# A change to a kernel

A Trainium2 kernel in raw Bass. Each change is traced through the code before it is run; then its result is given, and at the end why.

## The inputs

From the reference program:

~~~python
kernel_name = 'mk_conv_preact_d1_conv_nchw128_225164'
_drawn_inputs = setup_inputs
def setup_inputs(seed: int = 0):
    np.random.seed(seed)
    _w = jnp.asarray
    def _rec_inputs():
        import jax
        import jax.numpy as jnp
        _gk = jax.random.key(seed)
        x = -0.0002091 + 1 * jax.random.normal(jax.random.fold_in(_gk, 1), (64, 128, 56, 56), jnp.float32)
        return x
    x = _rec_inputs()
    def _L0_conv_setup():
        import jax, jax.numpy as jnp
        import numpy as np
        BN_EPS = 1e-05
        def binary_activation(x):
            out_fwd = jnp.sign(x)
            m1 = (x < -1.0).astype(x.dtype)
            m2 = (x < 0.0).astype(x.dtype)
            m3 = (x < 1.0).astype(x.dtype)
            out1 = -1.0 * m1 + (x * x + 2.0 * x) * (1.0 - m1)
            out2 = out1 * m2 + (-x * x + 2.0 * x) * (1.0 - m2)
            out3 = out2 * m3 + 1.0 * (1.0 - m3)
            return jax.lax.stop_gradient(out_fwd - out3) + out3
        def binary_conv3x3(x, w, stride=1):
            scale = jax.lax.stop_gradient(jnp.mean(jnp.abs(w), axis=(1, 2, 3), keepdims=True))
            bw_no_grad = jax.lax.stop_gradient(scale * jnp.sign(w))
            cw = jnp.clip(w, -1.0, 1.0)
            bw = bw_no_grad - jax.lax.stop_gradient(cw) + cw
            return jax.lax.conv_general_dilated(x, bw, window_strides=(stride, stride), padding=[(1, 1), (1, 1)], dimension_numbers=('NCHW', 'OIHW', 'NCHW'))
        def batchnorm_inference(y, gamma, beta, mean, var):
            inv = gamma * jax.lax.rsqrt(var + BN_EPS)
            return y * inv[None, :, None, None] + (beta - mean * inv)[None, :, None, None]
        key = jax.random.key(seed)
        k1, k2, k3 = jax.random.split(key, 3)
        N, Cin, Cout, H, W = (64, 128, 128, 56, 56)
        x = jax.random.normal(k1, (N, Cin, H, W), dtype=jnp.float32)
        weight = jax.random.normal(k2, (Cout, Cin, 3, 3), dtype=jnp.float32) * 0.1
        gamma = jnp.ones((Cout,), dtype=jnp.float32)
        beta = jnp.zeros((Cout,), dtype=jnp.float32)
        bn_mean = jnp.zeros((Cout,), dtype=jnp.float32)
        bn_var = jax.random.uniform(k3, (Cout,), dtype=jnp.float32)
        return {'x': x, 'weight': weight, 'gamma': gamma, 'beta': beta, 'bn_mean': bn_mean, 'bn_var': bn_var}
    _L0_conv_all = _L0_conv_setup()
    _L0_conv_in = {k: v for k, v in _L0_conv_all.items() if k in ('weight', 'gamma', 'beta', 'bn_mean', 'bn_var', )}
    del _L0_conv_all
    return {
        "x": x,
        "L0_conv_weight": _L0_conv_in["weight"],
        "L0_conv_gamma": _L0_conv_in["gamma"],
        "L0_conv_beta": _L0_conv_in["beta"],
        "L0_conv_bn_mean": _L0_conv_in["bn_mean"],
        "L0_conv_bn_var": _L0_conv_in["bn_var"],
    }
def setup_inputs(seed=0):
    import zlib
    import numpy as np
    out = dict(_drawn_inputs(seed))
    spreads = {'L0_conv_gamma': (1.0, 0.2), 'L0_conv_beta': (0.0, 0.513), 'L0_conv_bn_mean': (0.0, 0.328)}
    factors = {}
    for name, (base, spread) in spreads.items():
        noise = np.random.default_rng([zlib.crc32(name.encode()), seed]).standard_normal(out[name].shape)
        drawn = base * np.exp(spread * noise) if base else spread * noise
        out[name] = jnp.asarray(drawn.astype(out[name].dtype))
    for name, factor in factors.items():
        out[name] = (out[name] * factor).astype(out[name].dtype)
    return out
~~~

## The kernel

This version passes the check below.

~~~python
from contextlib import ExitStack
import concourse.bass as bass
from concourse import mybir
F32 = mybir.dt.float32
F32R = mybir.dt.float32r
BF16 = mybir.dt.bfloat16
FP16 = mybir.dt.float16
FP8 = mybir.dt.float8e4
ALU = mybir.AluOpType
ACT = mybir.ActivationFunctionType
AX_X = mybir.AxisListType.X
GN_EPS = 1e-5
BN_EPS = 1e-5
GROUPS = 32
B = 3072.0
def gn_binary_conv_kernel(nc: bass.Bass, x: bass.AP, weight: bass.AP, gamma: bass.AP, beta: bass.AP,
                          bn_mean: bass.AP, bn_var: bass.AP, out: bass.AP):
    N, C, H, W = x.shape
    O, _, KH, KW = weight.shape
    assert C == 128 and O == 128 and KH == 3 and KW == 3 and H % 8 == 0 and N % 2 == 0
    CG = C // GROUPS
    HW = H * W
    TAPS = KH * KW
    TERMS = C * TAPS
    assert 2 * TERMS < B and TERMS * (B + 1) < 2 ** 24
    UNIT = 2.0 ** -20
    TICK = 2.0 ** -24
    assert TERMS < 2048 and B * UNIT / TICK < 65504
    P = N // 2
    NB = 6
    ROWS = 8
    CHUNK = ROWS * W
    CHUNKS = H // ROWS
    GR = [(0, 4), (4, 7)]
    G = len(GR)
    PKR = [(0, 28), (28, 56)]
    PKN = len(PKR)
    PIECE = 448
    DPIECES = HW // PIECE
    TUP = 2 * DPIECES
    JP = 2
    JN = HW // JP
    WP = W + 2
    TURNS = 4
    assert CHUNKS == 7 and CHUNK <= 512 and DPIECES * PIECE == HW and JP * JN == HW
    x_v = x.rearrange("n c h w -> n c (h w)")
    out_v = out.rearrange("n c h w -> n c (h w)")
    w_v = weight.rearrange("o c kh kw -> o (c kh kw)")
    taps = [(ky, kx) for ky in range(KH) for kx in range(KW)]
    def there(n):
        return 0 <= n < P
    with ExitStack() as ctx:
        def sb(name, shape, dt=F32):
            return ctx.enter_context(nc.sbuf_tensor(name, shape, dt))
        def psum(name, shape, dt=F32):
            return ctx.enter_context(nc.psum_tensor(name, shape, dt))
        def sem(name):
            return ctx.enter_context(nc.semaphore(name))
        xt = [sb(f"xt{i}", [C, 2, HW]) for i in range(NB)]
        s = sb("s", [C, 2, H, W], FP8)
        pk = [sb(f"pk{i}", [C, H + 2, WP], F32R) for i in range(2)]
        bot = sb("bot", [O, HW], FP16)
        junk = sb("junk", [C, HW], FP8)
        tuples = [sb(f"tuples{i}", [C, TUP, 3]) for i in range(2)]
        chan = [sb(f"chan{i}", [C, 2, 3]) for i in range(2)]
        spread = sb("spread", [C, 2, CG, 3])
        group = [sb(f"group{i}", [C, 2, 2]) for i in range(2)]
        vare = sb("vare", [C, 2])
        rstd = sb("rstd", [C, 2])
        xscale = sb("xscale", [C, 2])
        mr = sb("mr", [C, 2])
        xbias = sb("xbias", [C, 2])
        ident = sb("ident", [C, C], BF16)
        negb = sb("negb", [C, C], FP16)
        same = sb("same", [C, GROUPS, CG])
        place = sb("place", [C, CG])
        halfneg = sb("halfneg", [C, 2])
        gneps = sb("gneps", [C, 2])
        one = sb("one", [C, 2])
        wraw = xt[NB - 1][:, 1, 0:C * TAPS]
        wsign = xt[NB - 1][:, 1, C * TAPS:C * TAPS * 3 // 2].bitcast(BF16).rearrange("o (c t) -> o c t", t=TAPS)
        wT = sb("wT", [C, TAPS, O], F32R)
        wsum = sb("wsum", [O, 1])
        bn = sb("bn", [O, 4])
        bnvare = sb("bnvare", [O, 1])
        bnr = sb("bnr", [O, 1])
        inv = sb("inv", [O, 1])
        minv = sb("minv", [O, 1])
        obias = sb("obias", [O, 2])
        wmean = sb("wmean", [O, 2])
        oscale = [sb(f"oscale{i}", [O, 1]) for i in range(2)]
        conv = psum("conv", [O, CHUNKS, 512])
        small = psum("small", [C, 512])
        x_loaded = [[sem(f"x_loaded{i}_{h}") for h in range(2)] for i in range(NB)]
        stored = [[sem(f"stored{i}_{h}") for h in range(2)] for i in range(NB)]
        w_loaded = sem("w_loaded")
        bn_loaded = sem("bn_loaded")
        pool_step = sem("pool_step")
        ident_ready = sem("ident_ready")
        same_ready = sem("same_ready")
        bn_ready = sem("bn_ready")
        w_signed = sem("w_signed")
        w_turned = sem("w_turned")
        w_ready = sem("w_ready")
        const_ready = sem("const_ready")
        place_ready = sem("place_ready")
        wmean_ready = sem("wmean_ready")
        oscale_ready = sem("oscale_ready")
        act_mean = sem("act_mean")
        act_square = sem("act_square")
        pieces_done = sem("pieces_done")
        chan_ready = sem("chan_ready")
        spread_ready = sem("spread_ready")
        summed = sem("summed")
        group_ready = sem("group_ready")
        vare_ready = sem("vare_ready")
        rstd_ready = sem("rstd_ready")
        mr_ready = sem("mr_ready")
        affine_ready = sem("affine_ready")
        signed = sem("signed")
        scaled = sem("scaled")
        packed = sem("packed")
        sums_done = sem("sums_done")
        bot_ready = sem("bot_ready")
        top_ready = sem("top_ready")
        top_done = sem("top_done")
        bot_done = sem("bot_done")
        block = ctx.enter_context(nc.Block())
        @block.sync
        def _(sp):
            def weights():
                sp.dma_start(wraw, w_v).then_inc(w_loaded, 16)
            def load(n, h):
                b = n % NB
                if n >= NB:
                    sp.wait_ge(stored[b][h], 16 * G * (n // NB))
                elif n == NB - 1 and h == 1:
                    sp.wait_ge(w_signed, 2)
                    sp.wait_ge(w_turned, 1)
                sp.dma_start(xt[b][:, h, :], x_v[2 * n + h]).then_inc(x_loaded[b][h], 16)
            def store_first(n, g):
                lo, hi = GR[g][0] * CHUNK, GR[g][1] * CHUNK
                sp.wait_ge(top_done, G * n + g + 1)
                sp.dma_start(out_v[2 * n, :, lo:hi], xt[n % NB][:, 0, lo:hi]).then_inc(stored[n % NB][0], 16)
            def store_second(n, g):
                lo, hi = GR[g][0] * CHUNK, GR[g][1] * CHUNK
                sp.wait_ge(bot_done, G * n + g + 1)
                sp.dma_start(out_v[2 * n + 1, :, lo:hi], xt[n % NB][:, 1, lo:hi]).then_inc(stored[n % NB][1], 16)
            weights()
            for n in range(NB):
                load(n, 0)
                load(n, 1)
            for n in range(0, P + 2, 2):
                for m in (n, n + 1):
                    if there(m - 1):
                        store_first(m - 1, 1)
                        store_second(m - 1, 1)
                    if there(m):
                        store_first(m, 0)
                        store_second(m, 0)
                for m in (n + NB - 1, n + NB):
                    if NB <= m < P:
                        load(m, 0)
                        load(m, 1)
            for b in range(NB):
                for h in range(2):
                    sp.wait_ge(stored[b][h], 16 * G * ((P - 1 - b) // NB + 1))
        @block.gpsimd
        def _(pool):
            count = [0]
            def chain(ins):
                count[0] += 1
                ins.then_inc(pool_step, 1)
                pool.wait_ge(pool_step, count[0])
            chain(pool.memset(ident[:, :], 0.0))
            pool.affine_select(out=ident[:, :], in_=ident[:, :], compare_op=ALU.not_equal, fill=1.0, base=0,
                               pattern=[[-1, C]], channel_multiplier=1).then_inc(ident_ready, 1)
            chain(pool.memset(same[:, :, :], 1.0))
            chain(pool.affine_select(out=same[:, :, :], in_=same[:, :, :], compare_op=ALU.is_ge, fill=0.0, base=0,
                                     pattern=[[-CG, GROUPS], [0, CG]], channel_multiplier=1))
            pool.affine_select(out=same[:, :, :], in_=same[:, :, :], compare_op=ALU.is_ge, fill=0.0, base=CG - 1,
                               pattern=[[CG, GROUPS], [0, CG]], channel_multiplier=-1).then_inc(same_ready, 1)
            chain(pool.memset(halfneg[:, :], -0.5))
            chain(pool.memset(gneps[:, :], GN_EPS))
            chain(pool.memset(one[:, :], 1.0))
            pool.wait_ge(bn_loaded, 64)
            chain(pool.tensor_scalar(bnvare[:, :], bn[:, 3:4], BN_EPS, None, ALU.add))
            chain(pool.tensor_tensor(bnr[:, :], bnvare[:, :], halfneg[:, 0:1], ALU.pow))
            chain(pool.tensor_tensor(inv[:, :], bnr[:, :], bn[:, 0:1], ALU.mult))
            chain(pool.tensor_tensor(minv[:, :], inv[:, :], bn[:, 2:3], ALU.mult))
            chain(pool.tensor_tensor(obias[:, 0:1], bn[:, 1:2], minv[:, :], ALU.subtract))
            pool.tensor_tensor(obias[:, 1:2], bn[:, 1:2], minv[:, :], ALU.subtract).then_inc(bn_ready, 1)
            pool.wait_ge(bn_ready, 1)
            def parameters(n):
                pool.wait_ge(group_ready, 2 * (n + 1))
                pool.tensor_tensor(vare[:, :], group[n % 2][:, :, 1], gneps[:, :], ALU.add).then_inc(vare_ready, 1)
                pool.wait_ge(vare_ready, n + 1)
                pool.tensor_tensor(rstd[:, :], vare[:, :], halfneg[:, :], ALU.pow).then_inc(rstd_ready, 1)
                pool.wait_ge(rstd_ready, n + 1)
                pool.tensor_tensor(mr[:, :], group[n % 2][:, :, 0], rstd[:, :], ALU.mult).then_inc(mr_ready, 1)
                pool.tensor_tensor(xscale[:, :], rstd[:, :], one[:, :], ALU.add).then_inc(affine_ready, 1)
                pool.wait_ge(mr_ready, n + 1)
                pool.tensor_tensor(xbias[:, :], obias[:, :], mr[:, :], ALU.subtract).then_inc(affine_ready, 1)
                pool.wait_ge(affine_ready, 2 * (n + 1))
            def scale(n, h):
                pool.wait_ge(signed, 2 * n + h + 1)
                for q in range(JP):
                    part = xt[n % NB][:, h, q * JN:(q + 1) * JN]
                    pool.tensor_scalar(part, part, xscale[:, h:h + 1], xbias[:, h:h + 1], ALU.mult, ALU.add)\
                        .then_inc(scaled, 1)
            def spread_out(n):
                if n >= 1:
                    pool.wait_ge(summed, n)
                pool.wait_ge(act_square, n + 1)
                pool.wait_ge(chan_ready, n + 1)
                pool.tensor_tensor(spread[:, :, :, :], chan[n % 2][:, :, :].unsqueeze(2).to_broadcast([C, 2, CG, 3]),
                                   place[:, :].unsqueeze(1).unsqueeze(3).to_broadcast([C, 2, CG, 3]), ALU.mult)\
                    .then_inc(spread_ready, 1)
            pool.wait_ge(place_ready, 1)
            spread_out(0)
            spread_out(1)
            for n in range(P):
                parameters(n)
                scale(n, 0)
                scale(n, 1)
                if there(n + 2):
                    spread_out(n + 2)
        @block.scalar
        def _(act):
            for i, vec in enumerate((gamma, beta, bn_mean, bn_var)):
                act.dma_start(bn[:, i:i + 1], vec.rearrange("(c a) -> c a", a=1)).then_inc(bn_loaded, 16)
            def weights():
                act.wait_ge(w_loaded, 16)
                act.activation(wsign.rearrange("o c t -> o (c t)"), wraw, ACT.Sign).then_inc(w_signed, 1)
                act.activation(wraw, wraw, ACT.Abs, accum_out=wsum[:, :]).then_inc(w_signed, 1)
            def mean(n):
                b = n % NB
                if n >= 2:
                    act.wait_ge(spread_ready, n - 1)
                if n >= 1:
                    act.wait_ge(act_square, n)
                act.wait_ge(x_loaded[b][0], 16 * (n // NB + 1))
                act.activation(junk[:, :], xt[b][:, 0, :], ACT.Copy, saturate=False, scale=1.0 / HW,
                               accum_out=chan[n % 2][:, 0, 1:2]).then_inc(act_mean, 1)
            def squares(n):
                act.wait_ge(act_mean, n + 1)
                act.activation(junk[:, :], xt[n % NB][:, 0, :], ACT.Square, saturate=False, scale=-1.0,
                               bias=chan[n % 2][:, 0, 1:2], accum_out=chan[n % 2][:, 0, 2:3]).then_inc(act_square, 1)
            def sign(n, h):
                act.wait_ge(group_ready, 2 * n + h + 1)
                if n >= 1:
                    act.wait_ge(packed, PKN * n)
                act.activation(s[:, h, :, :].rearrange("c h w -> c (h w)"), xt[n % NB][:, h, :], ACT.Sign, saturate=False, scale=-1.0,
                               bias=group[n % 2][:, h, 0:1]).then_inc(signed, 1)
            def second(n, g):
                lo, hi = GR[g]
                act.wait_ge(sums_done, G * n + g + 1)
                if n >= 1:
                    act.wait_ge(bot_done, G * (n - 1) + g + 1)
                    act.wait_ge(top_ready, G * (n - 1) + g + 1)
                act.activation(bot[:, lo * CHUNK:hi * CHUNK].rearrange("o (q m) -> o q m", q=hi - lo),
                               conv[:, lo:hi, 0:CHUNK], ACT.Copy, scale=TICK / (B * UNIT)).then_inc(bot_ready, 1)
            act.wait_ge(const_ready, 1)
            for n in range(-3, P):
                if n == -3:
                    weights()
                if there(n):
                    second(n, 0)
                if there(n + 2):
                    squares(n + 2)
                if there(n + 3):
                    mean(n + 3)
                if there(n):
                    second(n, 1)
                if there(n + 2):
                    sign(n + 2, 0)
                    sign(n + 2, 1)
        @block.tensor
        def _(pe):
            pe.wait_ge(ident_ready, 1)
            pe.wait_ge(w_signed, 1)
            for t in range(TAPS):
                turned = conv[:, t // TURNS, :].bitcast(BF16)[:, (t % TURNS) * O:(t % TURNS + 1) * O]
                last = pe.transpose(turned, wsign[:, :, t], ident[:, :])
            last.then_inc(w_turned, 1)
            pe.wait_ge(same_ready, 1)
            pe.wait_ge(const_ready, 2)
            def sum_group(n):
                pe.wait_ge(spread_ready, n + 1)
                if n >= 1:
                    pe.wait_ge(group_ready, 2 * n)
                pe.matmul(small[:, 0:2 * CG * 3], same[:, :, :].rearrange("c g k -> c (g k)"),
                          spread[:, :, :, :].rearrange("c i k j -> c (i k j)"), start=True, stop=True)\
                    .then_inc(summed, 1)
            def sums(n, c):
                g = [lo <= c < hi for lo, hi in GR].index(True)
                need = [hi >= min(H, ROWS * (c + 1) + 1) for lo, hi in PKR].index(True) + 1
                pe.wait_ge(packed, PKN * n + need)
                if n >= 1:
                    pe.wait_ge(top_done, G * (n - 1) + g + 1)
                for t in range(TAPS):
                    ky, kx = taps[t]
                    last = pe.matmul(conv[:, c, 0:CHUNK], wT[:, t, :],
                                     pk[n % 2][:, c * ROWS + ky:(c + 1) * ROWS + ky, kx:kx + W],
                                     start=(t == 0), stop=(t == TAPS - 1))
                if c + 1 == GR[g][1]:
                    last.then_inc(sums_done, 1)
            def take_out(n, g):
                pe.wait_ge(bot_ready, G * n + g + 1)
                for c in range(*GR[g]):
                    last = pe.matmul(conv[:, c, 0:CHUNK], negb[:, :], bot[:, c * CHUNK:(c + 1) * CHUNK],
                                     start=False, stop=True, skip_group_check=True)
                last.then_inc(top_ready, 1)
            for n in range(-1, P + 1):
                if n == 0:
                    pe.wait_ge(w_ready, 1)
                if there(n):
                    sums(n, 0)
                if there(n + 1):
                    sum_group(n + 1)
                if there(n):
                    sums(n, 1)
                if there(n - 1):
                    take_out(n - 1, 1)
                if there(n):
                    sums(n, 2)
                    sums(n, 3)
                    sums(n, 4)
                    take_out(n, 0)
                    sums(n, 5)
                    sums(n, 6)
        @block.vector
        def _(dve):
            for b in range(2):
                dve.memset(pk[b][:, 0:1, :].bitcast(F32), 0.0)
                dve.memset(pk[b][:, H + 1:H + 2, :].bitcast(F32), 0.0)
                dve.memset(pk[b][:, 1:H + 1, 0:1].bitcast(F32), 0.0)
                dve.memset(pk[b][:, 1:H + 1, WP - 1:WP].bitcast(F32), 0.0)
                dve.memset(chan[b][:, 0, 0:1], float(HW))
                last = dve.memset(chan[b][:, 1, 0:1], 1.0)
            last.then_inc(const_ready, 1)
            dve.wait_ge(ident_ready, 1)
            dve.tensor_scalar(negb[:, :], ident[:, :], -B * UNIT / TICK, None, ALU.mult).then_inc(const_ready, 1)
            dve.tensor_reduce(place[:, :], ident[:, :].rearrange("c (g k) -> c k g", k=CG), AX_X, ALU.add)\
                .then_inc(place_ready, 1)
            dve.wait_ge(place_ready, 1)
            def weights():
                dve.wait_ge(w_turned, 1)
                for t in range(0, TAPS, TURNS):
                    m = min(TURNS, TAPS - t)
                    last = dve.tensor_scalar(wT[:, t:t + m, :].rearrange("c t o -> c (t o)"),
                                             conv[:, t // TURNS, :].bitcast(BF16)[:, 0:m * O], UNIT, None, ALU.mult)
                last.then_inc(w_ready, 1)
                dve.wait_ge(w_signed, 2)
                for i, step in enumerate((UNIT, TICK)):
                    last = dve.tensor_scalar(wmean[:, i:i + 1], wsum[:, :], -1.0 / (TERMS * step), None, ALU.mult)
                last.then_inc(wmean_ready, 1)
                dve.wait_ge(wmean_ready, 1)
                dve.wait_ge(bn_ready, 1)
                for i in range(2):
                    last = dve.tensor_tensor(oscale[i][:, :], wmean[:, i:i + 1], inv[:, :], ALU.mult)
                last.then_inc(oscale_ready, 1)
                dve.wait_ge(oscale_ready, 1)
            def pieces(n):
                b = n % NB
                dve.wait_ge(x_loaded[b][1], 16 * (n // NB + 1))
                for i in range(DPIECES):
                    last = dve.bn_stats(tuples[n % 2][:, 2 * i:2 * i + 2, :].rearrange("c k j -> c (k j)"),
                                        xt[b][:, 1, i * PIECE:(i + 1) * PIECE])
                last.then_inc(pieces_done, 1)
            def channel_tuples(n):
                dve.wait_ge(pieces_done, n + 1)
                dve.bn_aggr(chan[n % 2][:, 1, 1:3], tuples[n % 2][:, :, :].rearrange("c k j -> c (k j)"))\
                    .then_inc(chan_ready, 1)
            def group_mean(n):
                if n >= 2:
                    dve.wait_ge(signed, 2 * (n - 1))
                    dve.wait_ge(affine_ready, 2 * (n - 1))
                dve.wait_ge(summed, n + 1)
                for h in range(2):
                    dve.bn_aggr(group[n % 2][:, h, :], small[:, h * CG * 3:(h + 1) * CG * 3]).then_inc(group_ready, 1)
            def pack(n, p):
                dve.wait_ge(signed, 2 * (n + 1))
                if n >= 2:
                    dve.wait_ge(sums_done, G * (n - 1))
                lo, hi = PKR[p]
                dve.scalar_tensor_tensor(out=pk[n % 2][:, 1 + lo:1 + hi, 1:1 + W], in0=s[:, 1, lo:hi, :], scalar=B,
                                         in1=s[:, 0, lo:hi, :], op0=ALU.mult, op1=ALU.add).then_inc(packed, 1)
            def finish_first(n, g):
                lo, hi = GR[g]
                dve.wait_ge(scaled, 2 * JP * n + JP)
                dve.wait_ge(top_ready, G * n + g + 1)
                part = xt[n % NB][:, 0, lo * CHUNK:hi * CHUNK].rearrange("o (q m) -> o q m", q=hi - lo)
                dve.scalar_tensor_tensor(out=part, in0=conv[:, lo:hi, 0:CHUNK], scalar=oscale[0][:, 0:1], in1=part,
                                         op0=ALU.mult, op1=ALU.add).then_inc(top_done, 1)
            def finish_second(n, g):
                lo, hi = GR[g][0] * CHUNK, GR[g][1] * CHUNK
                dve.wait_ge(scaled, 2 * JP * (n + 1))
                dve.wait_ge(bot_ready, G * n + g + 1)
                part = xt[n % NB][:, 1, lo:hi]
                dve.scalar_tensor_tensor(out=part, in0=bot[:, lo:hi], scalar=oscale[1][:, 0:1], in1=part,
                                         op0=ALU.mult, op1=ALU.add).then_inc(bot_done, 1)
            for n in range(-2, P + 1):
                if n == -2:
                    weights()
                if there(n + 1):
                    group_mean(n + 1)
                if there(n + 2):
                    pieces(n + 2)
                    channel_tuples(n + 2)
                if there(n - 1):
                    finish_first(n - 1, 1)
                    finish_second(n - 1, 1)
                if there(n + 1):
                    pack(n + 1, 0)
                if there(n):
                    finish_first(n, 0)
                    finish_second(n, 0)
                if there(n + 1):
                    pack(n + 1, 1)
_INS = ['x', 'L0_conv_weight', 'L0_conv_gamma', 'L0_conv_beta', 'L0_conv_bn_mean', 'L0_conv_bn_var']
_OUTS = [((64, 128, 56, 56), 'float32')]
def kernel(**inputs):
    import numpy as _np
    import concourse.bacc as _bacc
    from concourse import mybir as _mybir
    from concourse.bass_utils import run_bass_kernel_spmd as _run
    nc = _bacc.Bacc("TRN2", target_bir_lowering=False, num_devices=1)
    arrays, args = {}, []
    for name in _INS:
        a = _np.ascontiguousarray(inputs[name])
        arrays[f"in_{name}_dram"] = a
        args.append(nc.dram_tensor(f"in_{name}_dram", a.shape, _mybir.dt.from_np(a.dtype), kind="ExternalInput").ap())
    for i, (shape, dtype) in enumerate(_OUTS):
        dt = _mybir.dt.from_np(_np.dtype(dtype))
        args.append(nc.dram_tensor(f"out_{i}_dram", shape, dt, kind="ExternalOutput").ap())
    gn_binary_conv_kernel(nc, *args)
    r = _run(nc, [arrays], core_ids=[0])
    got = tuple(r.results[0][f"out_{i}_dram"] for i in range(len(_OUTS)))
    return got[0]
~~~

## The check

Each version is built for the chip and then run in the instruction-level simulator with its race detector on. The run must end, and the outputs must be finite and agree with the reference within bounds. A version can fail by a data race, a semaphore race, a deadlock, NaN or inf, wrong values, a read of memory that it has not written, or a refusal by the build. The simulator fills memory that was never written with NaN and refuses most reads of bytes that still belong to an earlier tile.

## Change 1, to the kernel above

~~~diff
--- before.py
+++ after.py
@@ -34,10 +34,14 @@
     GR = [(0, 4), (4, 7)]
     G = len(GR)
     PKR = [(0, 28), (28, 56)]
-    PKN = len(PKR)
+    PKR0 = [(0, 9), (9, 25), (25, 56)]
+    HALF = HW // 2
+    PIECE0 = 392
+    LATE = 3
     PIECE = 448
     DPIECES = HW // PIECE
     TUP = 2 * DPIECES
+    TUP0 = 2 * (HW // PIECE0)
     JP = 2
     JN = HW // JP
     WP = W + 2
@@ -49,6 +53,14 @@
     taps = [(ky, kx) for ky in range(KH) for kx in range(KW)]
     def there(n):
         return 0 <= n < P
+    def rows(n):
+        return PKR0 if n == 0 else PKR
+    def all_packed(n):
+        return len(PKR0) + len(PKR) * n
+    def all_signed(n, h):
+        return 1 + h * len(PKR0) if n == 0 else len(PKR0) + 2 * n + h
+    def landed(n):
+        return 16 * (n // NB + (0 if n % NB == 0 else 1))
     with ExitStack() as ctx:
         def sb(name, shape, dt=F32):
             return ctx.enter_context(nc.sbuf_tensor(name, shape, dt))
@@ -62,6 +74,8 @@
         bot = sb("bot", [O, HW], FP16)
         junk = sb("junk", [C, HW], FP8)
         tuples = [sb(f"tuples{i}", [C, TUP, 3]) for i in range(2)]
+        tuples0 = [sb(f"tuples_first{h}", [C, TUP0, 3]) for h in range(2)]
+        chan0 = sb("chan_first", [C, 2, 3])
         chan = [sb(f"chan{i}", [C, 2, 3]) for i in range(2)]
         spread = sb("spread", [C, 2, CG, 3])
         group = [sb(f"group{i}", [C, 2, 2]) for i in range(2)]
@@ -92,6 +106,7 @@
         conv = psum("conv", [O, CHUNKS, 512])
         small = psum("small", [C, 512])
         x_loaded = [[sem(f"x_loaded{i}_{h}") for h in range(2)] for i in range(NB)]
+        half_loaded = [[sem(f"half_loaded{h}_{i}") for i in range(2)] for h in range(2)]
         stored = [[sem(f"stored{i}_{h}") for h in range(2)] for i in range(NB)]
         w_loaded = sem("w_loaded")
         bn_loaded = sem("bn_loaded")
@@ -109,6 +124,10 @@
         act_mean = sem("act_mean")
         act_square = sem("act_square")
         pieces_done = sem("pieces_done")
+        pieces0_done = sem("pieces0_done")
+        chan0_ready = sem("chan0_ready")
+        spread0_ready = sem("spread0_ready")
+        summed0 = sem("summed0")
         chan_ready = sem("chan_ready")
         spread_ready = sem("spread_ready")
         summed = sem("summed")
@@ -137,7 +156,12 @@
                 elif n == NB - 1 and h == 1:
                     sp.wait_ge(w_signed, 2)
                     sp.wait_ge(w_turned, 1)
-                sp.dma_start(xt[b][:, h, :], x_v[2 * n + h]).then_inc(x_loaded[b][h], 16)
+                if n == 0:
+                    for i in range(2):
+                        sp.dma_start(xt[0][:, h, i * HALF:(i + 1) * HALF], x_v[h, :, i * HALF:(i + 1) * HALF])\
+                            .then_inc(half_loaded[h][i], 16)
+                else:
+                    sp.dma_start(xt[b][:, h, :], x_v[2 * n + h]).then_inc(x_loaded[b][h], 16)
             def store_first(n, g):
                 lo, hi = GR[g][0] * CHUNK, GR[g][1] * CHUNK
                 sp.wait_ge(top_done, G * n + g + 1)
@@ -183,14 +207,15 @@
             chain(pool.memset(halfneg[:, :], -0.5))
             chain(pool.memset(gneps[:, :], GN_EPS))
             chain(pool.memset(one[:, :], 1.0))
-            pool.wait_ge(bn_loaded, 64)
-            chain(pool.tensor_scalar(bnvare[:, :], bn[:, 3:4], BN_EPS, None, ALU.add))
-            chain(pool.tensor_tensor(bnr[:, :], bnvare[:, :], halfneg[:, 0:1], ALU.pow))
-            chain(pool.tensor_tensor(inv[:, :], bnr[:, :], bn[:, 0:1], ALU.mult))
-            chain(pool.tensor_tensor(minv[:, :], inv[:, :], bn[:, 2:3], ALU.mult))
-            chain(pool.tensor_tensor(obias[:, 0:1], bn[:, 1:2], minv[:, :], ALU.subtract))
-            pool.tensor_tensor(obias[:, 1:2], bn[:, 1:2], minv[:, :], ALU.subtract).then_inc(bn_ready, 1)
-            pool.wait_ge(bn_ready, 1)
+            def normalization():
+                pool.wait_ge(bn_loaded, 64)
+                chain(pool.tensor_scalar(bnvare[:, :], bn[:, 3:4], BN_EPS, None, ALU.add))
+                chain(pool.tensor_tensor(bnr[:, :], bnvare[:, :], halfneg[:, 0:1], ALU.pow))
+                chain(pool.tensor_tensor(inv[:, :], bnr[:, :], bn[:, 0:1], ALU.mult))
+                chain(pool.tensor_tensor(minv[:, :], inv[:, :], bn[:, 2:3], ALU.mult))
+                chain(pool.tensor_tensor(obias[:, 0:1], bn[:, 1:2], minv[:, :], ALU.subtract))
+                pool.tensor_tensor(obias[:, 1:2], bn[:, 1:2], minv[:, :], ALU.subtract).then_inc(bn_ready, 1)
+                pool.wait_ge(bn_ready, 1)
             def parameters(n):
                 pool.wait_ge(group_ready, 2 * (n + 1))
                 pool.tensor_tensor(vare[:, :], group[n % 2][:, :, 1], gneps[:, :], ALU.add).then_inc(vare_ready, 1)
@@ -203,23 +228,38 @@
                 pool.tensor_tensor(xbias[:, :], obias[:, :], mr[:, :], ALU.subtract).then_inc(affine_ready, 1)
                 pool.wait_ge(affine_ready, 2 * (n + 1))
             def scale(n, h):
-                pool.wait_ge(signed, 2 * n + h + 1)
+                pool.wait_ge(signed, all_signed(n, h))
                 for q in range(JP):
+                    if h == 1 and q == JP - 1 and there(n + 1):
+                        pool.wait_ge(packed, all_packed(n) + 1)
                     part = xt[n % NB][:, h, q * JN:(q + 1) * JN]
                     pool.tensor_scalar(part, part, xscale[:, h:h + 1], xbias[:, h:h + 1], ALU.mult, ALU.add)\
                         .then_inc(scaled, 1)
+            def spread_first(h):
+                pool.wait_ge(chan0_ready, h + 1)
+                pool.tensor_tensor(spread[:, h, :, :], chan0[:, h, :].unsqueeze(1).to_broadcast([C, CG, 3]),
+                                   place[:, :].unsqueeze(2).to_broadcast([C, CG, 3]), ALU.mult)\
+                    .then_inc(spread0_ready, 1)
             def spread_out(n):
-                if n >= 1:
-                    pool.wait_ge(summed, n)
-                pool.wait_ge(act_square, n + 1)
-                pool.wait_ge(chan_ready, n + 1)
+                if n == 1:
+                    pool.wait_ge(summed0, 2)
+                else:
+                    pool.wait_ge(summed, n - 1)
+                pool.wait_ge(act_square, n)
+                pool.wait_ge(chan_ready, n)
                 pool.tensor_tensor(spread[:, :, :, :], chan[n % 2][:, :, :].unsqueeze(2).to_broadcast([C, 2, CG, 3]),
                                    place[:, :].unsqueeze(1).unsqueeze(3).to_broadcast([C, 2, CG, 3]), ALU.mult)\
                     .then_inc(spread_ready, 1)
             pool.wait_ge(place_ready, 1)
-            spread_out(0)
+            spread_first(0)
+            spread_first(1)
+            normalization()
+            parameters(0)
+            scale(0, 0)
             spread_out(1)
-            for n in range(P):
+            scale(0, 1)
+            spread_out(2)
+            for n in range(1, P):
                 parameters(n)
                 scale(n, 0)
                 scale(n, 1)
@@ -233,25 +273,36 @@
                 act.wait_ge(w_loaded, 16)
                 act.activation(wsign.rearrange("o c t -> o (c t)"), wraw, ACT.Sign).then_inc(w_signed, 1)
                 act.activation(wraw, wraw, ACT.Abs, accum_out=wsum[:, :]).then_inc(w_signed, 1)
+                act.wait_ge(w_turned, 1)
+                for t in range(0, TAPS, TURNS):
+                    m = min(TURNS, TAPS - t)
+                    act.activation(wT[:, t:t + m, :].rearrange("c t o -> c (t o)"),
+                                   conv[:, t // TURNS, :].bitcast(BF16)[:, 0:m * O], ACT.Copy, scale=UNIT)\
+                        .then_inc(w_ready, 1)
             def mean(n):
                 b = n % NB
+                if n >= 3:
+                    act.wait_ge(spread_ready, n - 2)
                 if n >= 2:
-                    act.wait_ge(spread_ready, n - 1)
-                if n >= 1:
-                    act.wait_ge(act_square, n)
-                act.wait_ge(x_loaded[b][0], 16 * (n // NB + 1))
+                    act.wait_ge(act_square, n - 1)
+                act.wait_ge(x_loaded[b][0], landed(n))
                 act.activation(junk[:, :], xt[b][:, 0, :], ACT.Copy, saturate=False, scale=1.0 / HW,
                                accum_out=chan[n % 2][:, 0, 1:2]).then_inc(act_mean, 1)
             def squares(n):
-                act.wait_ge(act_mean, n + 1)
+                act.wait_ge(act_mean, n)
                 act.activation(junk[:, :], xt[n % NB][:, 0, :], ACT.Square, saturate=False, scale=-1.0,
                                bias=chan[n % 2][:, 0, 1:2], accum_out=chan[n % 2][:, 0, 2:3]).then_inc(act_square, 1)
             def sign(n, h):
                 act.wait_ge(group_ready, 2 * n + h + 1)
                 if n >= 1:
-                    act.wait_ge(packed, PKN * n)
+                    act.wait_ge(packed, all_packed(n - 1))
                 act.activation(s[:, h, :, :].rearrange("c h w -> c (h w)"), xt[n % NB][:, h, :], ACT.Sign, saturate=False, scale=-1.0,
                                bias=group[n % 2][:, h, 0:1]).then_inc(signed, 1)
+            def sign_rows(p):
+                act.wait_ge(group_ready, 2)
+                lo, hi = PKR0[p]
+                act.activation(s[:, 1, lo:hi, :].rearrange("c h w -> c (h w)"), xt[0][:, 1, lo * W:hi * W], ACT.Sign,
+                               saturate=False, scale=-1.0, bias=group[0][:, 1, 0:1]).then_inc(signed, 1)
             def second(n, g):
                 lo, hi = GR[g]
                 act.wait_ge(sums_done, G * n + g + 1)
@@ -261,17 +312,40 @@
                 act.activation(bot[:, lo * CHUNK:hi * CHUNK].rearrange("o (q m) -> o q m", q=hi - lo),
                                conv[:, lo:hi, 0:CHUNK], ACT.Copy, scale=TICK / (B * UNIT)).then_inc(bot_ready, 1)
             act.wait_ge(const_ready, 1)
-            for n in range(-3, P):
-                if n == -3:
-                    weights()
-                if there(n):
-                    second(n, 0)
+            weights()
+            sign(0, 0)
+            for p in range(len(PKR0)):
+                sign_rows(p)
+            mean(1)
+            squares(1)
+            second(0, 0)
+            sign(1, 0)
+            sign(1, 1)
+            second(0, 1)
+            mean(2)
+            squares(2)
+            sign(2, 0)
+            second(1, 0)
+            sign(2, 1)
+            mean(3)
+            second(1, 1)
+            squares(3)
+            mean(4)
+            sign(3, 0)
+            second(2, 0)
+            sign(3, 1)
+            second(2, 1)
+            squares(4)
+            mean(5)
+            sign(4, 0)
+            sign(4, 1)
+            for n in range(3, P):
+                second(n, 0)
                 if there(n + 2):
                     squares(n + 2)
                 if there(n + 3):
                     mean(n + 3)
-                if there(n):
-                    second(n, 1)
+                second(n, 1)
                 if there(n + 2):
                     sign(n + 2, 0)
                     sign(n + 2, 1)
@@ -285,17 +359,23 @@
             last.then_inc(w_turned, 1)
             pe.wait_ge(same_ready, 1)
             pe.wait_ge(const_ready, 2)
+            def sum_first(h):
+                pe.wait_ge(spread0_ready, h + 1)
+                if h == 1:
+                    pe.wait_ge(group_ready, 1)
+                pe.matmul(small[:, h * CG * 3:(h + 1) * CG * 3], same[:, :, :].rearrange("c g k -> c (g k)"),
+                          spread[:, h, :, :].rearrange("c k j -> c (k j)"), start=True, stop=True)\
+                    .then_inc(summed0, 1)
             def sum_group(n):
-                pe.wait_ge(spread_ready, n + 1)
-                if n >= 1:
-                    pe.wait_ge(group_ready, 2 * n)
+                pe.wait_ge(spread_ready, n)
+                pe.wait_ge(group_ready, 2 * n)
                 pe.matmul(small[:, 0:2 * CG * 3], same[:, :, :].rearrange("c g k -> c (g k)"),
                           spread[:, :, :, :].rearrange("c i k j -> c (i k j)"), start=True, stop=True)\
                     .then_inc(summed, 1)
             def sums(n, c):
                 g = [lo <= c < hi for lo, hi in GR].index(True)
-                need = [hi >= min(H, ROWS * (c + 1) + 1) for lo, hi in PKR].index(True) + 1
-                pe.wait_ge(packed, PKN * n + need)
+                need = [hi >= min(H, ROWS * (c + 1) + 1) for lo, hi in rows(n)].index(True) + 1
+                pe.wait_ge(packed, all_packed(n) - len(rows(n)) + need)
                 if n >= 1:
                     pe.wait_ge(top_done, G * (n - 1) + g + 1)
                 for t in range(TAPS):
@@ -311,12 +391,13 @@
                     last = pe.matmul(conv[:, c, 0:CHUNK], negb[:, :], bot[:, c * CHUNK:(c + 1) * CHUNK],
                                      start=False, stop=True, skip_group_check=True)
                 last.then_inc(top_ready, 1)
-            for n in range(-1, P + 1):
-                if n == 0:
-                    pe.wait_ge(w_ready, 1)
+            sum_first(0)
+            sum_first(1)
+            pe.wait_ge(w_ready, 3)
+            for n in range(P + 1):
                 if there(n):
                     sums(n, 0)
-                if there(n + 1):
+                if there(n + 1) and n >= LATE:
                     sum_group(n + 1)
                 if there(n):
                     sums(n, 1)
@@ -324,6 +405,9 @@
                     take_out(n - 1, 1)
                 if there(n):
                     sums(n, 2)
+                if there(n + 1) and n < LATE:
+                    sum_group(n + 1)
+                if there(n):
                     sums(n, 3)
                     sums(n, 4)
                     take_out(n, 0)
@@ -337,7 +421,8 @@
                 dve.memset(pk[b][:, 1:H + 1, 0:1].bitcast(F32), 0.0)
                 dve.memset(pk[b][:, 1:H + 1, WP - 1:WP].bitcast(F32), 0.0)
                 dve.memset(chan[b][:, 0, 0:1], float(HW))
-                last = dve.memset(chan[b][:, 1, 0:1], 1.0)
+                dve.memset(chan[b][:, 1, 0:1], 1.0)
+                last = dve.memset(chan0[:, b, 0:1], 1.0)
             last.then_inc(const_ready, 1)
             dve.wait_ge(ident_ready, 1)
             dve.tensor_scalar(negb[:, :], ident[:, :], -B * UNIT / TICK, None, ALU.mult).then_inc(const_ready, 1)
@@ -345,12 +430,6 @@
                 .then_inc(place_ready, 1)
             dve.wait_ge(place_ready, 1)
             def weights():
-                dve.wait_ge(w_turned, 1)
-                for t in range(0, TAPS, TURNS):
-                    m = min(TURNS, TAPS - t)
-                    last = dve.tensor_scalar(wT[:, t:t + m, :].rearrange("c t o -> c (t o)"),
-                                             conv[:, t // TURNS, :].bitcast(BF16)[:, 0:m * O], UNIT, None, ALU.mult)
-                last.then_inc(w_ready, 1)
                 dve.wait_ge(w_signed, 2)
                 for i, step in enumerate((UNIT, TICK)):
                     last = dve.tensor_scalar(wmean[:, i:i + 1], wsum[:, :], -1.0 / (TERMS * step), None, ALU.mult)
@@ -361,29 +440,41 @@
                     last = dve.tensor_tensor(oscale[i][:, :], wmean[:, i:i + 1], inv[:, :], ALU.mult)
                 last.then_inc(oscale_ready, 1)
                 dve.wait_ge(oscale_ready, 1)
+            def pieces_first(h):
+                for i in range(HW // PIECE0):
+                    if i * PIECE0 % HALF == 0:
+                        dve.wait_ge(half_loaded[h][i * PIECE0 // HALF], 16)
+                    last = dve.bn_stats(tuples0[h][:, 2 * i:2 * i + 2, :].rearrange("c k j -> c (k j)"),
+                                        xt[0][:, h, i * PIECE0:(i + 1) * PIECE0])
+                last.then_inc(pieces0_done, 1)
+                dve.wait_ge(pieces0_done, h + 1)
+                dve.bn_aggr(chan0[:, h, 1:3], tuples0[h][:, :, :].rearrange("c k j -> c (k j)")).then_inc(chan0_ready, 1)
+            def group_mean_first(h):
+                dve.wait_ge(summed0, h + 1)
+                dve.bn_aggr(group[0][:, h, :], small[:, h * CG * 3:(h + 1) * CG * 3]).then_inc(group_ready, 1)
             def pieces(n):
                 b = n % NB
-                dve.wait_ge(x_loaded[b][1], 16 * (n // NB + 1))
+                dve.wait_ge(x_loaded[b][1], landed(n))
                 for i in range(DPIECES):
                     last = dve.bn_stats(tuples[n % 2][:, 2 * i:2 * i + 2, :].rearrange("c k j -> c (k j)"),
                                         xt[b][:, 1, i * PIECE:(i + 1) * PIECE])
                 last.then_inc(pieces_done, 1)
             def channel_tuples(n):
-                dve.wait_ge(pieces_done, n + 1)
+                dve.wait_ge(pieces_done, n)
                 dve.bn_aggr(chan[n % 2][:, 1, 1:3], tuples[n % 2][:, :, :].rearrange("c k j -> c (k j)"))\
                     .then_inc(chan_ready, 1)
             def group_mean(n):
                 if n >= 2:
-                    dve.wait_ge(signed, 2 * (n - 1))
+                    dve.wait_ge(signed, all_signed(n - 2, 1))
                     dve.wait_ge(affine_ready, 2 * (n - 1))
-                dve.wait_ge(summed, n + 1)
+                dve.wait_ge(summed, n)
                 for h in range(2):
                     dve.bn_aggr(group[n % 2][:, h, :], small[:, h * CG * 3:(h + 1) * CG * 3]).then_inc(group_ready, 1)
             def pack(n, p):
-                dve.wait_ge(signed, 2 * (n + 1))
+                dve.wait_ge(signed, 2 + p if n == 0 else all_signed(n, 1))
                 if n >= 2:
                     dve.wait_ge(sums_done, G * (n - 1))
-                lo, hi = PKR[p]
+                lo, hi = rows(n)[p]
                 dve.scalar_tensor_tensor(out=pk[n % 2][:, 1 + lo:1 + hi, 1:1 + W], in0=s[:, 1, lo:hi, :], scalar=B,
                                          in1=s[:, 0, lo:hi, :], op0=ALU.mult, op1=ALU.add).then_inc(packed, 1)
             def finish_first(n, g):
@@ -400,9 +491,32 @@
                 part = xt[n % NB][:, 1, lo:hi]
                 dve.scalar_tensor_tensor(out=part, in0=bot[:, lo:hi], scalar=oscale[1][:, 0:1], in1=part,
                                          op0=ALU.mult, op1=ALU.add).then_inc(bot_done, 1)
-            for n in range(-2, P + 1):
-                if n == -2:
-                    weights()
+            pieces_first(0)
+            group_mean_first(0)
+            pieces_first(1)
+            group_mean_first(1)
+            for p in range(len(PKR0)):
+                pack(0, p)
+            weights()
+            pieces(1)
+            channel_tuples(1)
+            group_mean(1)
+            pieces(2)
+            channel_tuples(2)
+            finish_first(0, 0)
+            pack(1, 0)
+            pack(1, 1)
+            finish_second(0, 0)
+            finish_first(0, 1)
+            group_mean(2)
+            finish_second(0, 1)
+            pieces(3)
+            channel_tuples(3)
+            pack(2, 0)
+            finish_first(1, 0)
+            finish_second(1, 0)
+            pack(2, 1)
+            for n in range(2, P + 1):
                 if there(n + 1):
                     group_mean(n + 1)
                 if there(n + 2):
~~~

### Trace

1. Hunks in order.
   - Constants: `PKR0` (3 row ranges), `PIECE0`=392, `HALF`=1568, `TUP0`=16, `LATE`=3; helpers `rows`, `all_packed`, `all_signed`, `landed`.
   - New SBUF `tuples0`, `chan0`; new semaphores `half_loaded`, `pieces0_done`, `chan0_ready`, `spread0_ready`, `summed0`.
   - SP: pair 0 loads in halves.
   - Pool: `normalization()` is deferred; `spread_first`; renumbered `spread_out`; the last quarter of `scale` waits on `packed`.
   - ACT: `wT` is filled here; `sign_rows`; renumbered `mean` and `squares`; the first trips are hand-ordered.
   - PE: `sum_first`, `w_ready` 3, `sum_group` placed by `LATE`.
   - DVE: `pieces_first`, `group_mean_first`, three packs for pair 0, and a hand-ordered start.

2. Space and shapes. `tuples0` adds 2·16·3·4 = 384 bytes and `chan0` adds 24. The large tiles (xt 150528, s 6272, pk 26912, bot 6272, junk 3136, wT 4608) give 197728; constants and statistics add under 3 KiB, so more than 10 KiB remains below 208 KiB. Eight pieces of 392 cover 3136, and piece 4 starts at 1568. The broadcasts in `spread_first` are [C,4,3] on both sides.

3. Who orders the half loads? `pieces_first(h)` waits `half_loaded[h][0]` at i=0 and `half_loaded[h][1]` at i=4, each at 16 with one DMA per semaphore. `sign(0,0)` needs `group_ready` 1 and `sign_rows` needs 2, both downstream of all bn_stats of that half. Pool's `scale` needs `signed` 1, then 4. So every reader of xt[0] follows the landings. Slot 0's `x_loaded` now starts with pair 6: `landed(6)`=16, `landed(7)`=32, `landed(1)`=16, `landed(12)`=32. These match the increments.

4. Is `chan0` written before Pool reads it? The memsets fill column 0 for both b, and bn_aggr fills 1:3 before `chan0_ready`. DVE is a strict FIFO, and the aggregate reads `tuples0` behind `pieces0_done` h+1. The tuple (1, mean, var) equals the form that `chan[:, 1]` uses, and bn_aggr over `small` weights four equal channels, so the values hold.

5. `small` and `spread`. `sum_first(1)` waits `group_ready` 1, so DVE's read of the bank is over before PE writes columns 12:24. `group_mean_first(1)` waits `summed0` 2. `sum_group(1)` waits `group_ready` 2. `spread_out(1)` overwrites `spread` after `summed0` 2, and `spread_out(2)` after `summed` 1. No overlap.

6. Weights on ACT. The transposes end with `w_turned`; three activations read conv banks 0, 1 and 2 as bf16 (any dtype may be read from PSUM) and each adds to `w_ready`. PE meanwhile writes only `small`, another bank, and waits `w_ready` 3 before `sums(0,0)`. All four taps of a bank lie in one activation, and tap 8 is alone in bank 2. The product ±2^-20 is exact. `load(5,1)` still waits `w_signed` 2 and `w_turned` 1 before it overwrites wsign.

7. Counting `signed` and `packed`. `signed`: sign(0,0) gives 1, rows give 2, 3, 4, pair 1 gives 5, 6, pair 2 gives 7, 8. `all_signed(0,1)`=4, `(1,0)`=5, `(2,1)`=8. `packed`: 3, 5, 7. `pack(0,p)` waits 2+p, exactly its rows. `sums(0,c)` needs 9, 17, 25, 33 rows, giving `packed` 1, 2, 2, 3. For pair 1: 5−2+1=4 for c=0..2 and 5 from c=3. The last pair, 31, reaches 65 packed, and `scale(31,1)` skips the new wait.

8. Does Pool's new wait close a cycle? `scale(0,1)` q=1 needs `packed` 4, from `pack(1,0)`. Ahead of it on DVE are `weights()` (needs `bn_ready`, issued earlier on Pool), `group_mean(1)` and `finish_first(0,0)`. `group_mean(1)` needs `sum_group(1)`, which needs `spread_out(1)`; that is queued before `scale(0,1)`. `finish_first(0,0)` needs `scaled` 2, which `scale(0,0)` supplies, and `top_ready` 1, reached through `second(0,0)` after `sums(0,3)`. `pack(1,0)` then needs `signed` 6; signs of pair 1 need `group_ready` 3, 4 and `packed` 3. `finish_second(0,0)`, which needs `scaled` 4, stands after both packs. No cycle.

9. Next trips. `finish_first(0,1)` needs `top_ready` 2: PE does `sums(1,0)`, `sums(1,1)`, `take_out(0,1)`, with `bot_ready` 2 from `second(0,1)`. `group_mean(2)` needs `sum_group(2)`, placed after `sums(1,2)`; `spread_out(2)` needs `act_square` 2 and `chan_ready` 2, both earlier in their queues. ACT puts `second(1,0)` before `sign(2,1)`; it needs `sums_done` 3 and `bot_done` 1, already available without `pack(2,0)`. `scale(1,1)` needs `packed` 6, and `pack(2,0)` precedes `finish_second(1,0)`.

10. Pairs 3 and 4. `sum_group(3)` follows `sums(2,2)`; `sign(3,0)` needs `group_ready` 7 and `packed` 7. `second(2,0)` needs `sums_done` 5 and `bot_done` 3, then `sign(3,1)` frees `pack(3,0)`. `sum_group(4)` runs after `sums(3,0)`, which needs `packed` 8 and `top_done` 5, both supplied by DVE trip 2. `sign(4,0)` needs `packed` 9 from that trip's last pack. In a middle trip n, `pack(n+1,0)` stands before `finish_second(n,0)`, and the preceding `finish_second(n-1,1)` needs only the previous pack. The last trip's `take_out(31,1)` is kept.

11. Are the reused statistics buffers safe? `mean(3)` writes chan[1] after `spread_ready` 1; `mean(4)` after `spread_ready` 2 and `act_square` 3; `squares(4)` after `act_mean` 4. DVE's `channel_tuples(3)` and `(4)` follow `group_mean(2)` and `(3)`, hence the Pool reads of pairs 1 and 2. `group_mean(2)` overwrites group[0] after `signed` 4 and `affine_ready` 2. The junk order holds under the shifted counts.

12. Semaphore sources. `w_ready` is raised by ACT only, `signed` by ACT, `packed` and `group_ready` by DVE. `pool_step` stays consistent because `chain` keeps one counter and the new spreads do not touch it. `obias` is complete by `bn_ready` 1 before `parameters(0)`.

13. Forecast: no fault found. The riskiest addition is Pool's wait on `packed` inside `scale`, closed by `pack(n+1,0)` standing ahead of `finish_second(n,0)` on DVE, with `spread_out(1)` issued before `scale(0,1)`. A pass is expected.

Verdict before the run: it passes the check (chance of passing: 88 in 100).

### Result

The version passed the check.

## Why change 1 passed

A near version failed with a semaphore race:

~~~text
SemaphoreRace: DVE (I-4667) waits for semaphore $100 x_loaded0_0 >= 16, which can be met by SP (I-53) (incremented it to 16) and also by SP (I-54) (incremented it to 32): on hardware the wait may pass after either.
~~~

From that version to this one (the hunks that bear on the fault; 4 others are left out):

~~~diff
--- before.py
+++ after.py
@@ -61,5 +61,5 @@
         return 1 + h * len(PKR0) if n == 0 else len(PKR0) + 2 * n + h
     def landed(n):
-        return 16 * (n // NB + 1) + (16 if n % NB == 0 else 0)
+        return 16 * (n // NB + (0 if n % NB == 0 else 1))
     with ExitStack() as ctx:
         def sb(name, shape, dt=F32):
@@ -107,4 +107,5 @@
         small = psum("small", [C, 512])
         x_loaded = [[sem(f"x_loaded{i}_{h}") for h in range(2)] for i in range(NB)]
+        half_loaded = [[sem(f"half_loaded{h}_{i}") for i in range(2)] for h in range(2)]
         stored = [[sem(f"stored{i}_{h}") for h in range(2)] for i in range(NB)]
         w_loaded = sem("w_loaded")
@@ -157,6 +158,7 @@
                     sp.wait_ge(w_turned, 1)
                 if n == 0:
-                    for lo in (0, HALF):
-                        sp.dma_start(xt[b][:, h, lo:lo + HALF], x_v[h, :, lo:lo + HALF]).then_inc(x_loaded[b][h], 16)
+                    for i in range(2):
+                        sp.dma_start(xt[0][:, h, i * HALF:(i + 1) * HALF], x_v[h, :, i * HALF:(i + 1) * HALF])\
+                            .then_inc(half_loaded[h][i], 16)
                 else:
                     sp.dma_start(xt[b][:, h, :], x_v[2 * n + h]).then_inc(x_loaded[b][h], 16)
@@ -426,5 +444,5 @@
                 for i in range(HW // PIECE0):
                     if i * PIECE0 % HALF == 0:
-                        dve.wait_ge(x_loaded[0][h], 16 * (i * PIECE0 // HALF + 1))
+                        dve.wait_ge(half_loaded[h][i * PIECE0 // HALF], 16)
                     last = dve.bn_stats(tuples0[h][:, 2 * i:2 * i + 2, :].rearrange("c k j -> c (k j)"),
                                         xt[0][:, h, i * PIECE0:(i + 1) * PIECE0])
~~~

The place where the near version broke is the split load of pair 0. `pieces_first` starts on the first half of a channel block while the second may still be in flight, so each half needs a count that only its own DMA can supply. `half_loaded[h][i]` gives four semaphores, each raised once by 16, and `dve.wait_ge(half_loaded[h][i * PIECE0 // HALF], 16)` names the half about to be read.

The near version sent both halves of a block to `x_loaded[b][h]` and waited for 16, then 32. Its message shows the flaw: the DVE wait on `x_loaded0_0 >= 16` can be met by I-53 or by I-54. The rule is in the message, and the Trainium skill's DMA page gives the reason. A DMA's 16 increments come from engines that finish independently, so two DMAs in flight on one semaphore can reach 16 between them before the first has landed.

Moving pair 0 off `x_loaded` also changes slot 0's later counts. `landed` now gives 16 for pair 6 and 32 for pair 12, matching one full load each. Those loads stay apart because `sp.wait_ge(stored[b][h], 16 * G * (n // NB))` holds the next one until the slot's stores are done, and these follow the reads.

The trace in hindsight. The forecast was right. Step 3 decided it: it found one DMA per half semaphore, a wait of 16 on each, and `landed(6)`=16, `landed(7)`=32, which recount correctly. The counts 4, 5, 6 and 8 in steps 7 and 8, the 65 packs of the last pair and the 197728 bytes also recount. Step 13 named Pool's wait on `packed` as riskiest, while the near version's run shows the fault at the split load, which step 3 had already closed. The pass settles in the simulator that the hand-ordered starts of ACT, PE and DVE do not deadlock. Behaviour on a chip was not run.

To carry over. When one load is split into DMAs that may be in flight together and a reader waits for the first part alone, check that each part has its own semaphore, and recount every later threshold on the semaphore the split load left.
